# A change to a kernel

A Trainium2 kernel in Tile for eight cores. Each change is traced through the code before it is run; then its result is given, and at the end why.

## The inputs

From the reference program:

~~~python
kernel_name = 'mk_recurrent_d1_jaxref_r8_742706'
~~~

The reference program's inputs, by name, type and shape, before any split over the cores:

~~~text
L0_attn_hidden_states: bfloat16 [4, 512, 256]
L0_attn_in_proj_w: bfloat16 [1344, 256]
L0_attn_conv_w: bfloat16 [768, 4]
L0_attn_conv_b: bfloat16 [768]
L0_attn_dt_bias: bfloat16 [64]
L0_attn_A_log: bfloat16 [64]
L0_attn_D: bfloat16 [64]
L0_attn_norm_w: bfloat16 [512]
L0_attn_out_proj_w: bfloat16 [256, 512]
L0_ffn_w_gate_up: bfloat16 [2048, 256]
L0_ffn_w_proj: bfloat16 [256, 1024]
~~~

## The kernel

This version passes the check below.

~~~python
import numpy as np
import ml_dtypes
import concourse.bass as bass
from concourse import mybir
BF = mybir.dt.bfloat16
F32 = mybir.dt.float32
ACT = mybir.ActivationFunctionType
OP = mybir.AluOpType
AX = mybir.AxisListType
G8 = [list(range(8))]
A8 = ("core_a", "core_b", "hbm")
def input_shard_spec():
    return {
        "L0_attn_hidden_states": (("core_a", "core_b"), None, None),
        "L0_ffn_w_gate_up": (A8, None),
        "L0_ffn_w_proj": (None, A8),
    }
LV = (64, 32, 16, 8, 4, 2)
def _decay_masks():
    k = np.arange(128)[:, None]
    s = np.arange(128)[None, :]
    c = [k > s]
    for m in LV[1:]:
        c.append((k > s) & (s % (2 * m) < m) & (k < 2 * m * (s // (2 * m)) + m))
    c.append((k == s + 1) & (s % 2 == 0))
    r = []
    for m in LV:
        t = np.arange(128)
        t = t[t % (2 * m) >= m][None, :]
        r.append((k >= 2 * m * (t // (2 * m)) + m) & (k <= t))
    r.append(k <= s)
    return np.concatenate(c + r, 1).astype(ml_dtypes.bfloat16)
def _pair_masks():
    s = np.arange(128)[:, None]
    t = np.arange(128)[None, :]
    c = [(s == t)]
    for m in LV[1:] + (1,):
        c.append((s // (2 * m) == t // (2 * m)) & (s % (2 * m) < m) & (t % (2 * m) >= m))
    return np.concatenate(c, 1).astype(ml_dtypes.bfloat16)
def kernel(tc, ins, outs):
    nc = tc.nc
    x_d = ins["L0_attn_hidden_states"]
    win_d = ins["L0_attn_in_proj_w"]
    cw_d = ins["L0_attn_conv_w"]
    cb_d = ins["L0_attn_conv_b"]
    out = outs[0]
    dm_d = nc.inline_tensor(_decay_masks(), name="dm_tab")
    pm_np = _pair_masks()
    pm_d = nc.inline_tensor(np.ascontiguousarray(pm_np[:, 128:]), name="pm_tab")
    id_np = np.concatenate([pm_np[:, :128], np.zeros((128, 1)), np.ones((128, 1))], 1).astype(ml_dtypes.bfloat16)
    id_d = nc.inline_tensor(id_np, name="id_tab")
    with tc.sbuf_pool(name="sb", bufs=1) as sb, tc.psum_pool(name="ps", bufs=4) as pp:
        def T(shape, dt, name):
            return sb.tile(shape, dt, name=name)
        def PS(shape=(128, 512), dt=F32, tag="pt"):
            return pp.tile(list(shape), dt, name=tag, tag=tag)
        wall = T([128, 8, 512], BF, "wall")
        wpj = T([128, 8, 256], BF, "wpj")
        Sall = T([128, 8, 512], BF, "Sall")
        oall = [T([128, 8, 256], BF, f"oall{b}") for b in range(2)]
        with tc.manual_schedule():
            def load_w(eng, dst, g, q):
                eng.dma_start(
                    out=dst[64 * q:64 * q + 64, :, :],
                    in_=win_d[512 * g:512 * g + 512, :].rearrange("(h k q) d -> q h k d", k=4, q=2)[q],
                )
            xt = T([128, 4, 256], BF, "xt")
            nc.sync.dma_start(out=xt[:], in_=x_d[0].rearrange("(b p) d -> p b d", p=128))
            nc.scalar.preload_act_table_set("natural_log_exp_and_others")
            cwx = T([128, 4, 4], BF, "cwx")
            cwB = T([128, 2, 4], BF, "cwB")
            idt = T([128, 130], BF, "idt")
            nc.scalar.dma_start(out=idt[:], in_=id_d[:, :])
            winB = T([64, 5, 256], BF, "winB")
            winX = T([128, 4, 256], BF, "winX")
            winG = T([128, 4, 256], BF, "winG")
            nc.sync.dma_start(out=winB[:], in_=win_d[1024:1344, :].rearrange("(k p) d -> p k d", p=64))
            for q in range(2):
                nc.scalar.dma_start(out=cwx[64 * q:64 * q + 64], in_=cw_d[0:512, :].rearrange("(h k q) i -> q h k i", k=4, q=2)[q])
            load_w(nc.sync, winX, 1, 0)
            load_w(nc.gpsimd, winX, 1, 1)
            nc.gpsimd.dma_start(out=cwB[:], in_=cw_d[512:768, :].rearrange("(k p) i -> p k i", p=128))
            alog = T([128, 64], BF, "alog")
            nc.gpsimd.dma_start(out=alog[:], in_=ins["L0_attn_A_log"][:].unsqueeze(0).broadcast_to([128, 64]))
            dtb = T([1, 64], BF, "dtb")
            nc.gpsimd.dma_start(out=dtb[:], in_=ins["L0_attn_dt_bias"][:].unsqueeze(0))
            cbr = T([1, 768], BF, "cbr")
            nc.gpsimd.dma_start(out=cbr[:], in_=cb_d[:].unsqueeze(0))
            load_w(nc.sync, winG, 0, 0)
            load_w(nc.sync, winG, 0, 1)
            fw = T([128, 12, 64], BF, "fw")
            nc.sync.dma_start(out=fw[:, 0:8, :], in_=ins["L0_ffn_w_gate_up"].rearrange("(r p) (g e) -> p r g e", p=128, e=64))
            nc.sync.dma_start(out=fw[:, 8:12, :], in_=ins["L0_ffn_w_proj"].rearrange("(r p) (g e) -> p r g e", p=128, e=64))
            dm = T([128, 1408], BF, "dm")
            nc.sync.dma_start(out=dm[:], in_=dm_d[:, :])
            dsk = T([128, 64], BF, "dsk")
            nc.gpsimd.dma_start(out=dsk[:], in_=ins["L0_attn_D"][:].unsqueeze(0).broadcast_to([128, 64]))
            wout = T([128, 2, 512], BF, "wout")
            nc.sync.dma_start(out=wout[:], in_=ins["L0_attn_out_proj_w"].rearrange("(r p) c -> p r c", p=128))
            pm = T([128, 768], BF, "pm")
            nc.sync.dma_start(out=pm[:], in_=pm_d[:, :])
            nw = T([128, 512], BF, "nw")
            nc.gpsimd.dma_start(out=nw[:], in_=ins["L0_attn_norm_w"][:].unsqueeze(0).broadcast_to([128, 512]))
            with tc.collective(replica_groups=G8, shared_outs=[wall[:], wpj[:], Sall[:], oall[0][:], oall[1][:]], sems=5) as cc:
                _body(nc, tc, sb, T, PS, cc, locals())
def _body(nc, tc, sb, T, PS, cc, L):
    (xt, idt, winB, winX, winG, cwx, cwB, dtb, alog, cbr, dm, fw, dsk, pm, wout, nw, wall, wpj, Sall, oall, out) = (
        L[n] for n in "xt idt winB winX winG cwx cwB dtb alog cbr dm fw dsk pm wout nw wall wpj Sall oall out".split())
    sem_w, sem_p, sem_s, sem_0, sem_1 = cc.sems
    V, P, A = nc.vector, nc.gpsimd, nc.scalar
    ident = idt[:, 0:128]
    def bc(ap, n):
        return ap.unsqueeze(1).broadcast_to([128, n, 64])
    def ph(ap):
        return ap.rearrange("s b (p h) -> s b p h", h=64)
    def ph1(ap):
        return ap.rearrange("s (p h) -> s p h", h=64)
    def wb(w2):
        return w2.unsqueeze(2).broadcast_to([128, 2, 8, 64])
    ep = T([128, 4], F32, "ep")
    V.memset(ep[:, 0:1], 1e-5)
    V.memset(ep[:, 1:2], float(np.finfo(np.float32).eps))
    mh = T([128, 2], F32, "mh")
    V.memset(mh[:], -0.5)
    ones = T([128, 256], BF, "ones")
    V.memset(ones[:], 1.0)
    def warm(n, tag="pt"):
        pwm = PS(tag=tag)
        for _ in range(n):
            nc.tensor.matmul(pwm[:, 0:256], lhsT=ones[:, 0:128], rhs=ones[:], start=True, stop=True)
    warm(14)
    pid_v = V.partition_id()
    half_v = pid_v % 2
    prv = nc.s_assert_within(pid_v - half_v, 0, 7)
    own = [nc.s_assert_within(half_v * 2 + b, 0, 3) for b in range(2)]
    st = T([128, 3, 6], F32, "st")
    mv = T([128, 3, 2], F32, "mv")
    def xown(b):
        return xt[:, bass.ds(own[b], 1), :].rearrange("p a d -> p (a d)") if b < 2 else xt[:, 1, :]
    for b in range(3):
        V.bn_stats(out=st[:, b, :], in_=xown(b))
    for b in range(3):
        V.bn_aggr(out=mv[:, b, :], in_=st[:, b, :])
    cwf = T([128, 6, 4], F32, "cwf")
    dgB = T([128, 2, 4, 128], BF, "dgB")
    dgX = [T([128, 4, 128], BF, f"dgX{k}") for k in range(4)]
    def diag(eng, k, i):
        o = dgB[:, k - 4, i, :] if k >= 4 else dgX[k][:, i, :]
        eng.tensor_scalar(out=o, in0=ident, scalar1=cwf[:, k, i:i + 1], scalar2=None, op0=OP.mult)
    rl = T([128, 3], F32, "rl")
    rs = T([128, 3], F32, "rs")
    A.activation(out=rl[:], in_=mv[:, :, 1], func=ACT.Ln, bias=ep[:, 0:1])
    A.activation(out=rs[:], in_=rl[:], func=ACT.Exp, scale=-0.5)
    flag = T([128, 1], F32, "flag")
    V.tensor_copy(flag[:], idt[:, bass.ds(128 + half_v, 1)])
    P.tensor_copy(cwf[:, 0:4], cwx[:])
    V.tensor_copy(cwf[:, 4:6], cwB[:])
    for i in range(2):
        diag(V, 5, i)
    xn = T([128, 3, 256], BF, "xn")
    rsh = T([128, 1], F32, "rsh")
    V.tensor_tensor(out=rsh[:], in0=rs[:, 2:3], in1=flag[:], op=OP.mult)
    for b in range(3):
        V.tensor_scalar(out=xn[:, b, :], in0=xown(b), scalar1=mv[:, b, 0:1], scalar2=rsh[:] if b == 2 else rs[:, b:b + 1], op0=OP.subtract, op1=OP.mult)
    for k, i in ((5, 2), (5, 3)):
        diag(V, k, i)
    for k in (3, 2):
        for i in range(4):
            diag(P, k, i)
    winT = T([128, 2, 512], BF, "winT")
    wgT = T([128, 2, 512], BF, "wgT")
    winBT = T([128, 2, 320], BF, "winBT")
    xnT = T([128, 2, 260], BF, "xnT")
    def copy(eng, out, in_):
        if eng is A:
            A.copy(out=out, in_=in_)
        else:
            eng.tensor_copy(out, in_)
    def w_tr(src, m, n, tag="pt"):
        pt = PS((128, 2, 512), BF, tag)
        for k in range(n):
            for kd in range(2):
                nc.tensor.transpose(pt[:, kd, m * k:m * k + m], src[:, k, kd * 128:kd * 128 + 128], ident[0:m, 0:m])
        return pt
    ptB = w_tr(winB, 64, 5)
    A.copy(out=winBT[:], in_=ptB[:, :, 0:320])
    ptX = w_tr(winX, 128, 4)
    pz = PS((128, 2, 64), tag="py")
    pbc = PS((128, 2, 256), tag="py")
    for j in range(2):
        nc.tensor.matmul(pbc[:, j, :], lhsT=cbr[0:1, 512 + 128 * j:640 + 128 * j], rhs=ones[0:1, :], start=j == 0, stop=False)
    pt = PS((128, 2, 512), BF)
    for b in range(2):
        for kd in range(2):
            nc.tensor.transpose(pt[:, kd, b * 128:b * 128 + 128], xn[:, b, kd * 128:kd * 128 + 128], ident)
    for kd in range(2):
        nc.tensor.transpose(pt[:, kd, 256:288], xn[96:128, 2, kd * 128:kd * 128 + 128], ident[96:128, 96:128])
    nc.tensor.matmul(pz[:], lhsT=ones[0:1, 0:128], rhs=dtb[0:1, :].unsqueeze(1).broadcast_to([1, 2, 64]), start=True, stop=False)
    V.tensor_copy(xnT[:, :, 4:260], pt[:, :, 0:256])
    V.tensor_copy(xnT[:, :, 1:4], pt[:, :, 285:288])
    A.copy(out=winT[:], in_=ptX[:])
    pcx = []
    for b in range(2):
        px = PS(tag="py")
        nc.tensor.matmul(px[:], lhsT=ones[0:1, 0:128], rhs=cbr[0:1, 0:512].rearrange("o (h p) -> o p h", p=8), start=True, stop=False)
        pcx.append(px)
    eA = T([128, 64], F32, "eA")
    A.activation(out=eA[:], in_=alog[:], func=ACT.Exp)
    for k, i in ((4, 0), (4, 1), (4, 2), (4, 3)):
        diag(V, k, i)
    for b in range(2):
        for kd in range(2):
            nc.tensor.matmul(pz[:, b, :], lhsT=xnT[:, kd, 4 + 128 * b:132 + 128 * b], rhs=winBT[:, kd, 256:320], start=False, stop=b == 1 and kd == 1)
    az = T([128, 2, 64], F32, "az")
    A.activation(out=az[:], in_=pz[:], func=ACT.Abs)
    ez = T([128, 2, 64], F32, "ez")
    A.activation(out=ez[:], in_=az[:], func=ACT.Exp, scale=-1.0)
    lz = T([128, 2, 64], F32, "lz")
    A.activation(out=lz[:], in_=ez[:], func=ACT.Ln, bias=1.0)
    xbB = T([128, 2, 260], BF, "xbB")
    xbX = T([128, 4, 260], BF, "xbX")
    pxk = {}
    def proj(k):
        px = pxk[k] = PS()
        for kd in range(2):
            lhsT = winBT[:, kd, 128 * (k - 4):128 * (k - 3)] if k >= 4 else winT[:, kd, 128 * k:128 * k + 128]
            nc.tensor.matmul(px[:, 0:259], lhsT=lhsT, rhs=xnT[:, kd, 1:260], start=kd == 0, stop=kd == 1)
    def proj_out(k, eng):
        copy(eng, xbB[:, k - 4, 1:260] if k >= 4 else xbX[:, k, 1:260], pxk[k][:, 0:259])
    proj(5)
    proj(4)
    for k in range(4):
        proj(k)
    proj_out(5, V)
    for k in range(4):
        proj_out(k, A)
    A.preload_act_table_set("exp_and_others")
    dtf = T([128, 2, 64], F32, "dtf")
    dt = T([128, 2, 64], BF, "dt")
    dA = T([128, 2, 2, 64], BF, "dA")
    proj_out(4, V)
    V.scalar_tensor_tensor(out=dtf[:], in0=pz[:], scalar=0.0, in1=lz[:], op0=OP.max, op1=OP.add)
    for q in range(2):
        V.scalar_tensor_tensor(out=dA[:, :, q, :], in0=dtf[:], scalar=-1.0, in1=bc(eA[:], 2), op0=OP.mult, op1=OP.mult)
    P.tensor_scalar(out=dt[:], in0=dtf[:], scalar1=0.125, scalar2=None, op0=OP.mult)
    for i in range(4):
        diag(V, 0, i)
    for i in range(4):
        diag(V, 1, i)
    wop = T([128, 2, 512], BF, "wop")
    def wop_part(r):
        P.tensor_tensor(out=wop[:, r, :].rearrange("m (p h) -> m p h", h=64), in0=wout[:, r, :].rearrange("m (h p) -> m p h", p=8), in1=nw[:].rearrange("m (h p) -> m p h", p=8), op=OP.mult)
    dskh = T([128, 64], BF, "dskh")
    P.tensor_scalar(out=dskh[:], in0=dsk[:], scalar1=0.5, scalar2=None, op0=OP.mult)
    for r in range(2):
        wop_part(r)
    BCt = [T([128, 256], BF, f"BC{j}") for j in range(2)]
    def conv_bc(j):
        for i in range(4):
            nc.tensor.matmul(pbc[:, j, :], lhsT=dgB[:, j, i, :], rhs=xbB[:, j, 1 + i:257 + i], start=False, stop=i == 3 and j == 0)
    conv_bc(1)
    conv_bc(0)
    xs = T([128, 2, 512], BF, "xs")
    thX = T([128, 2, 512], F32, "thX")
    def conv_x(b):
        for k in range(4):
            for i in range(4):
                nc.tensor.matmul(pcx[b][:, 128 * k:128 * k + 128], lhsT=xbX[:, k, 1 + i + 128 * b:129 + i + 128 * b], rhs=dgX[k][:, i, :], start=False, stop=k == 3 and i == 3)
    conv_x(0)
    thB = T([128, 2, 256], F32, "thB")
    dA2 = dA[:, :, 0, :]
    wE = T([128, 2, 2, 64], BF, "wE")
    wL = T([128, 7, 2, 64], BF, "wL")
    sfx = dm[:, 0:128]
    for j in (1, 0):
        A.activation(out=thB[:, j, :], in_=pbc[:, j, :], func=ACT.Tanh, scale=0.5)
    A.activation(out=thX[:, 0, :], in_=pcx[0][:], func=ACT.Tanh, scale=0.5)
    absum = T([128, 12], F32, "absum")
    V.tensor_reduce(out=absum[:], in_=fw[:], axis=AX.X, op=OP.add, apply_absolute_value=True)
    scb = T([128, 12], BF, "scb")
    V.tensor_scalar(out=scb[:], in0=absum[:], scalar1=1.0 / 64, scalar2=1e-8, op0=OP.mult, op1=OP.max)
    rsc = T([128, 12], F32, "rsc")
    V.reciprocal(out=rsc[:], in_=scb[:])
    for j in (1, 0):
        V.scalar_tensor_tensor(out=BCt[j][:], in0=thB[:, j, :], scalar=1.0, in1=pbc[:, j, :], op0=OP.add, op1=OP.mult)
    BT, CT = BCt
    V.scalar_tensor_tensor(out=xs[:, 0, :], in0=thX[:, 0, :], scalar=1.0, in1=pcx[0][:], op0=OP.add, op1=OP.mult)
    qr = T([128, 12, 64], BF, "qr")
    V.tensor_tensor(out=qr[:], in0=fw[:], in1=rsc[:].unsqueeze(2).broadcast_to([128, 12, 64]), op=OP.mult)
    MAGIC = 12582912.0
    qw = T([128, 12, 64], BF, "qw")
    V.tensor_scalar(out=qr[:], in0=qr[:], scalar1=-1.0, scalar2=1.0, op0=OP.max, op1=OP.min)
    V.tensor_scalar(out=qr[:], in0=qr[:], scalar1=MAGIC, scalar2=-MAGIC, op0=OP.add, op1=OP.add)
    P.tensor_tensor(out=qw[:], in0=qr[:], in1=scb[:].unsqueeze(2).broadcast_to([128, 12, 64]), op=OP.mult)
    pw = PS((128, 4, 128))
    nc.tensor.matmul(pw[:, 0, 0:64], lhsT=sfx, rhs=dA[:, 0, 0, :], start=True, stop=False)
    nc.tensor.matmul(pw[:, 0, 0:64], lhsT=ones[:, 0:128], rhs=dA[:, 1, 0, :], start=False, stop=True)
    nc.tensor.matmul(pw[:, 0, 64:128], lhsT=sfx, rhs=dA[:, 1, 0, :], start=True, stop=True)
    nc.tensor.matmul(pw[:, 1, 0:64], lhsT=sfx, rhs=dA[:, 0, 0, :], start=True, stop=True)
    nc.tensor.matmul(pw[:, 1, 64:128], lhsT=ones[:, 0:128], rhs=dA[:, 0, 0, :], start=True, stop=True)
    nc.tensor.matmul(pw[:, 2, :], lhsT=dm[0:64, 0:128], rhs=dA[0:64, :, 0, :], start=True, stop=True)
    nc.tensor.matmul(pw[:, 3, :], lhsT=dm[:, 128:256], rhs=dA2, start=True, stop=True)
    A.activation(out=wE[:], in_=pw[:, 0:2, :].rearrange("p i (b h) -> p i b h", b=2), func=ACT.Exp)
    A.activation(out=wL[:, 0:2], in_=pw[:, 2:4, :].rearrange("p i (b h) -> p i b h", b=2), func=ACT.Exp)
    conv_x(1)
    pb = PS((128, 2, 128), BF)
    for c in range(2):
        nc.tensor.transpose(pb[:, c, :], BT[:, 128 * c:128 * c + 128], ident)
    pg = PS((128, 4, 128))
    nc.tensor.matmul(pg[:, 0:2, :], lhsT=BT[:, 0:128], rhs=CT[:], start=True, stop=True)
    nc.tensor.matmul(pg[:, 2, :], lhsT=BT[:, 128:256], rhs=CT[:, 128:256], start=True, stop=True)
    pw2 = PS((128, 4, 128))
    for j in range(4):
        nc.tensor.matmul(pw2[:, j, :], lhsT=dm[:, 128 * (j + 2):128 * (j + 3)], rhs=dA2, start=True, stop=True)
    pw3 = PS((128, 4, 128))
    nc.tensor.matmul(pw3[:, 0, :], lhsT=dm[:, 768:896], rhs=dA2, start=True, stop=True)
    pwt = []
    for b in range(2):
        p_ = PS(tag="py")
        nc.tensor.matmul(p_[:], lhsT=dA[:, b].rearrange("k q h -> k (q h)"), rhs=dm[:, 896:1408], start=True, stop=True)
        pwt.append(p_)
    ptG = w_tr(winG, 128, 4)
    woT = T([128, 4, 256], BF, "woT")
    def out_w(r):
        pwo = PS((128, 4, 128), BF)
        for k in range(4):
            nc.tensor.transpose(pwo[:, k, :], wop[:, r, 128 * k:128 * k + 128], ident)
        return lambda: A.copy(out=woT[:, :, r * 128:r * 128 + 128], in_=pwo[:])
    out_w0 = out_w(0)
    warm(5)
    Bt = T([128, 2, 128], BF, "Bt")
    xdt = T([128, 2, 512], BF, "xdt")
    XE = T([128, 2, 512], BF, "XE")
    Gs = T([128, 3, 128], BF, "Gs")
    Dx = T([128, 2, 512], BF, "Dx")
    A.activation(out=thX[:, 1, :], in_=pcx[1][:], func=ACT.Tanh, scale=0.5)
    A.copy(out=Bt[:], in_=pb[:])
    V.tensor_tensor(out=ph1(xdt[:, 0, :]), in0=ph1(xs[:, 0, :]), in1=bc(dt[:, 0, :], 8), op=OP.mult)
    V.scalar_tensor_tensor(out=xs[:, 1, :], in0=thX[:, 1, :], scalar=1.0, in1=pcx[1][:], op0=OP.add, op1=OP.mult)
    V.tensor_tensor(out=ph1(XE[:, 0, :]), in0=ph1(xdt[:, 0, :]), in1=bc(wE[:, 0, 0, :], 8), op=OP.mult)
    V.tensor_tensor(out=ph1(xdt[:, 1, :]), in0=ph1(xs[:, 1, :]), in1=bc(dt[:, 1, :], 8), op=OP.mult)
    V.tensor_tensor(out=ph1(XE[:, 1, :]), in0=ph1(xdt[:, 1, :]), in1=bc(wE[:, 0, 1, :], 8), op=OP.mult)
    A.copy(out=Gs[:], in_=pg[:, 0:3, :])
    A.activation(out=wL[:, 2:6], in_=pw2[:].rearrange("p i (b h) -> p i b h", b=2), func=ACT.Exp)
    A.activation(out=wL[:, 6], in_=pw3[:, 0, :].rearrange("p (b h) -> p b h", b=2), func=ACT.Exp)
    ptq = PS((128, 8, 128), BF, "py")
    qf = qw[:].rearrange("p g e -> p (g e)")
    for kd in range(2):
        for r in range(2):
            nc.tensor.transpose(ptq[:, kd * 2 + r, :], qf[:, r * 256 + kd * 128:r * 256 + kd * 128 + 128], ident)
    for r in range(2):
        nc.tensor.transpose(ptq[:, 4 + r, :], qf[:, 512 + r * 128:640 + r * 128], ident)
    wT = []
    for b in range(2):
        w_ = T([128, 512], BF, f"wT{b}")
        A.activation(out=w_[:], in_=pwt[b][:], func=ACT.Exp)
        wT.append(w_)
    A.copy(out=wgT[:], in_=ptG[:])
    out_w0()
    qs = T([128, 768], BF, "qs")
    A.copy(out=qs[:], in_=ptq[:, 0:6, :].rearrange("p a b -> p (a b)"))
    i_w = cc.remote_dma_broadcast_einops(wall[:], qs[:, 0:512], remote_sem=sem_w, repeat="R p f -> S p R f")
    psS = PS()
    for b in range(2):
        nc.tensor.matmul(psS[:], lhsT=Bt[:, b, :], rhs=XE[:, b, :], start=b == 0, stop=b == 1)
    Ss = T([128, 512], BF, "Ss")
    A.copy(out=Ss[:], in_=psS[:])
    i_s = cc.remote_dma_broadcast_einops(Sall[:], Ss[:], remote_sem=sem_s, repeat="R p f -> S p R f")
    i_p = cc.remote_dma_broadcast_einops(wpj[:], qs[:, 512:768], remote_sem=sem_p, repeat="R p f -> S p R f")
    sg = T([128, 4, 256], BF, "sg")
    pgts = []
    for k2 in range(2):
        pgt = PS((128, 2, 256), tag="py")
        for k in range(2):
            for kd in range(2):
                nc.tensor.matmul(pgt[:, k, :], lhsT=wgT[:, kd, 256 * k2 + 128 * k:256 * k2 + 128 * k + 128], rhs=xnT[:, kd, 4:260], start=kd == 0, stop=kd == 1)
        pgts.append(pgt)
    def gate(k2):
        A.activation(out=sg[:, 2 * k2:2 * k2 + 2, :], in_=pgts[k2][:], func=ACT.Silu)
    GM = [T([128, 6, 128], BF, f"GM{b}") for b in range(2)]
    gd = T([128, 2], F32, "gd")
    wD = T([128, 2, 64], BF, "wD")
    junk = T([128, 4, 128], BF, "junk")
    def gmask(eng, b):
        eng.tensor_tensor(out=GM[b][:], in0=Gs[:, 2 * b, :].unsqueeze(1).broadcast_to([128, 6, 128]), in1=pm[:].rearrange("s (m t) -> s m t", t=128), op=OP.mult)
        eng.tensor_tensor_reduce(out=junk[:, b, :], in0=Gs[:, 2 * b, :], in1=ident, scale=1.0, scalar=0.0, op0=OP.mult, op1=OP.add, accum_out=gd[:, b:b + 1])
    X = [T([128, 2, 512], BF, f"X{j}") for j in range(7)]
    def build(j, eng):
        eng.tensor_tensor(out=ph(X[j][:]), in0=ph(xdt[:]), in1=wb(wL[:, j]), op=OP.mult)
    build(6, P)
    Xe = T([128, 512], BF, "Xe")
    gmask(V, 0)
    build(0, V)
    build(1, V)
    gmask(V, 1)
    for b in range(2):
        V.scalar_tensor_tensor(out=wD[:, b, :], in0=dt[:, b, :], scalar=gd[:, b:b + 1], in1=dskh[:], op0=OP.mult, op1=OP.add)
        P.tensor_tensor(out=ph1(Dx[:, b, :]), in0=ph1(xs[:, b, :]), in1=bc(wD[:, b, :], 8), op=OP.mult)
    P.tensor_tensor(out=ph1(Xe[:]), in0=ph1(xdt[:, 0, :]), in1=bc(wE[:, 1, 0], 8), op=OP.mult)
    def tsel(ap, m):
        return ap.rearrange("p k (n j) -> p k n j", j=2 * m)[:, :, :, m:2 * m]
    tt = {}
    def level_pair(j2, b):
        pj = PS((128, 2, 4, 64))
        for i in range(2):
            j = 2 * j2 + i
            m = LV[j]
            for k in range(4):
                if j == 0:
                    nc.tensor.matmul(pj[:, i, k, :], lhsT=X[0][0:64, b, 128 * k:128 * k + 128], rhs=Gs[0:64, 2 * b, 64:128], start=True, stop=True)
                else:
                    rhs = GM[b][:, j - 1, :].rearrange("s (n j) -> s n j", j=2 * m)[:, :, m:2 * m]
                    nc.tensor.matmul(pj[:, i, k, :].rearrange("c (n j) -> c n j", j=m), lhsT=X[j][:, b, 128 * k:128 * k + 128], rhs=rhs, start=True, stop=True)
        ev = sb.tile([128, 2, 4, 64], BF, name="ev", bufs=4)
        A.copy(out=ev[:], in_=pj[:])
        return ev
    def scale_pair(j2, b, ev):
        t_ = T([128, 2, 4, 64], BF, f"tt{j2}{b}")
        V.tensor_tensor(out=t_[:], in0=ev[:], in1=wT[b][:, 128 * j2:128 * j2 + 128].rearrange("c (i t) -> c i t", i=2).unsqueeze(2).broadcast_to([128, 2, 4, 64]), op=OP.mult)
        tt[j2, b] = t_
    hT = T([128, 8, 256], BF, "hT")
    hsq = T([128, 8, 256], BF, "hsq")
    def ffn(mm, mid=None):
        pga, pup = PS((128, 2, 256)), PS((128, 2, 256))
        for src, dst in ((mm, pga), (4 + mm, pup)):
            for j in range(2):
                for kd in range(2):
                    nc.tensor.matmul(dst[:, j, :], lhsT=wall[:, src, kd * 256 + j * 128:kd * 256 + j * 128 + 128], rhs=xnT[:, kd, 4:260], start=kd == 0, stop=kd == 1)
        u = sb.tile([128, 2, 256], BF, name="u", bufs=2)
        A.activation(out=u[:], in_=pga[:], func=ACT.Silu)
        if mid:
            mid()
        h_ = hT[:, 2 * mm:2 * mm + 2, :]
        V.tensor_tensor(out=h_, in0=u[:], in1=pup[:], op=OP.mult)
        (V if mm == 3 else P).tensor_tensor(out=hsq[:, 2 * mm:2 * mm + 2, :], in0=h_, in1=h_, op=OP.mult)
    cc.wait_inc(sem_w, i_w, acquire=[wall[:]])
    cc.wait_inc(sem_s, i_s, acquire=[Sall[:]])
    cc.wait_inc(sem_p, i_p, acquire=[wpj[:]])
    pys = {}
    def y_first(b):
        py = pys[b] = PS((128, 4, 128), tag="py")
        for k in range(4):
            ck = slice(128 * k, 128 * k + 128)
            nc.tensor.matmul(py[:, k, :], lhsT=Dx[:, b, ck], rhs=ident, start=k == 0, stop=False)
            nc.tensor.matmul(py[:, k, :].rearrange("c (n j) -> c n j", j=2)[:, :, 1], lhsT=X[6][:, b, ck], rhs=GM[b][:, 5, :].rearrange("s (n j) -> s n j", j=2)[:, :, 1], start=False, stop=False)
    def y_add(j2, b):
        for j in (2 * j2, 2 * j2 + 1):
            nc.tensor.matmul(tsel(pys[b][:], LV[j]), lhsT=ident, rhs=tt[j2, b][:, j % 2].rearrange("c k (n j) -> c k n j", j=LV[j]), start=False, stop=False)
    A.preload_act_table_set("silu_and_others")
    gate(0)
    ev00 = level_pair(0, 0)
    ev01 = level_pair(0, 1)
    build(2, V)
    build(3, V)
    scale_pair(0, 0, ev00)
    scale_pair(0, 1, ev01)
    warm(3)
    ev10 = level_pair(1, 0)
    ev11 = level_pair(1, 1)
    build(4, V)
    build(5, V)
    gate(1)
    scale_pair(1, 0, ev10)
    scale_pair(1, 1, ev11)
    out_w1 = out_w(1)
    ffn(0)
    out_w1()
    ev20 = level_pair(2, 0)
    ev21 = level_pair(2, 1)
    scale_pair(2, 0, ev20)
    scale_pair(2, 1, ev21)
    ffn(1)
    y_first(0)
    y_add(0, 0)
    y_add(1, 0)
    Sp = T([128, 2, 512], BF, "Sp")
    V.tensor_scalar(out=Sp[:, 0, :], in0=Sall[:, bass.ds(prv, 1), :].rearrange("p a f -> p (a f)"), scalar1=flag[:, 0:1], scalar2=None, op0=OP.mult)
    ffn(2)
    V.tensor_tensor(out=ph1(Sp[:, 1, :]), in0=ph1(Sp[:, 0, :]), in1=bc(wE[:, 1, 1], 8), op=OP.mult)
    y_first(1)
    y_add(0, 1)
    y_add(1, 1)
    y_add(2, 0)
    y_add(2, 1)
    t0 = []
    for b in range(2):
        p0 = PS((128, 4, 128))
        for k in range(4):
            ck = slice(128 * k, 128 * k + 128)
            nc.tensor.matmul(p0[:, k, :], lhsT=Sp[:, b, ck], rhs=CT[:, 128 * b:128 * b + 128], start=True, stop=b == 0)
            if b == 1:
                nc.tensor.matmul(p0[:, k, :], lhsT=Xe[:, ck], rhs=Gs[:, 1, :], start=False, stop=True)
        t_ = T([128, 4, 128], BF, f"t0{b}")
        V.tensor_tensor(out=t_[:], in0=p0[:], in1=wT[b][:, 384:512].unsqueeze(1).broadcast_to([128, 4, 128]), op=OP.mult)
        t0.append(t_)
    hgs = []
    def y_out(b):
        nc.tensor.matmul(pys[b][:], lhsT=ident, rhs=t0[b][:], start=False, stop=True)
        hg = T([128, 4, 128], BF, f"hg{b}")
        V.tensor_tensor(out=hg[:], in0=pys[b][:], in1=sg[:, :, 128 * b:128 * b + 128], op=OP.mult)
        hgs.append(hg)
    ffn(3, lambda: y_out(0))
    y_out(1)
    vv = T([128, 4], F32, "vv")
    iv = T([128, 4], F32, "iv")
    gg = T([128, 2, 256], F32, "gg")
    pq = PS((128, 2, 256))
    pf = [PS((128, 2, 256), tag="py") for b in range(2)]
    def down(ms):
        for b in range(2):
            for m in ms:
                nc.tensor.matmul(pf[b][:, 0, :], lhsT=hT[:, m, 128 * b:128 * b + 128], rhs=wpj[:, m, :], start=m == 0, stop=m == 7)
    def diag_mean(i, src, n, eps):
        V.tensor_tensor_reduce(out=junk[:, i, :], in0=src, in1=ident, scale=1.0 / n, scalar=eps, op0=OP.mult, op1=OP.add, accum_out=vv[:, i:i + 1])
    down(range(6))
    for b in range(2):
        for m in range(8):
            nc.tensor.matmul(pq[:, 0, b:b + 1], lhsT=hsq[:, m, 128 * b:128 * b + 128], rhs=ones[:, 0:1], start=m == 0, stop=m == 7)
    down((6, 7))
    V.tensor_scalar(out=vv[:, 0:2], in0=pq[:, 0, 0:2], scalar1=1.0 / 1024, scalar2=float(np.finfo(np.float32).eps), op0=OP.mult, op1=OP.add)
    P.tensor_tensor(out=iv[:, 0:2], in0=vv[:, 0:2], in1=mh[:], op=OP.pow)
    for b in range(2):
        A.activation(out=gg[:, b, :], in_=pf[b][:, 0, :], func=ACT.Silu, scale=iv[:, b:b + 1])
    pos, t1s = [], []
    def out_a(b):
        pgr = PS((128, 4, 128))
        for k in range(4):
            nc.tensor.matmul(pgr[:, 0, :], lhsT=hgs[b][:, k, :], rhs=hgs[b][:, k, :], start=k == 0, stop=k == 3)
        po = PS((128, 2, 256))
        for k in range(4):
            nc.tensor.matmul(po[:, 0, :], lhsT=hgs[b][:, k, :], rhs=woT[:, k, :], start=k == 0, stop=k == 3)
        diag_mean(2 + b, pgr[:, 0, :], 512, 1e-5)
        P.tensor_tensor(out=iv[:, 2 + b:3 + b], in0=vv[:, 2 + b:3 + b], in1=mh[:, 0:1], op=OP.pow)
        pos.append(po)
    def out_b(b):
        t1 = T([128, 256], F32, f"t1{b}")
        V.tensor_tensor(out=t1[:], in0=pos[b][:, 0, :], in1=gg[:, b, :], op=OP.mult)
        t1s.append(t1)
    def out_c(b):
        o_t = T([128, 256], BF, f"o_t{b}")
        V.scalar_tensor_tensor(out=o_t[:], in0=t1s[b][:], scalar=iv[:, 2 + b:3 + b], in1=xown(b), op0=OP.mult, op1=OP.add)
        sem_o = (sem_0, sem_1)[b]
        i_o = cc.remote_dma_broadcast_einops(oall[b][:], o_t[:], remote_sem=sem_o, repeat="R p f -> S p R f")
        cc.wait_inc(sem_o, i_o, acquire=[oall[b][:]])
        nc.sync.dma_start(out=out.rearrange("b (h t p) d -> p t (b h) d", p=128, t=2, h=2)[:, b], in_=oall[b][:])
    out_a(0)
    out_b(0)
    out_a(1)
    out_c(0)
    out_b(1)
    out_c(1)
~~~

## The check

Each version is built for the chip and then run in the instruction-level simulator with its race detector on. The run must end, and the outputs must be finite and agree with the reference within bounds. A version can fail by a data race, a semaphore race, a deadlock, NaN or inf, wrong values, a read of memory that it has not written, or a refusal by the build. The simulator fills memory that was never written with NaN and refuses most reads of bytes that still belong to an earlier tile. Tile gives a tile its slot at its first write; tiles of one tag take their slots in the order in which the code first writes them, while other ready work may be reordered; a deadlock over slots is found when the kernel is built.

## Change 1, to the kernel above

~~~diff
--- before.py
+++ after.py
@@ -2,6 +2,8 @@
 import ml_dtypes
 import concourse.bass as bass
 from concourse import mybir
+from concourse.libnrt import CoreAddress
+from concourse.replica_groups import get_dma_mask_from_physical, logical_to_physical_core_id
 BF = mybir.dt.bfloat16
 F32 = mybir.dt.float32
 ACT = mybir.ActivationFunctionType
@@ -16,6 +18,19 @@
         "L0_ffn_w_proj": (None, A8),
     }
 LV = (64, 32, 16, 8, 4, 2)
+def _route(arm, rank):
+    base = arm.logical - arm.logical % 8
+    src = logical_to_physical_core_id(arm.logical, arm.pa.node_id)
+    dst = logical_to_physical_core_id(base + rank, arm.pa.node_id)
+    a = CoreAddress.from_physical(dst)
+    return {"pid": a.pnc, "routing_id": a.rid, "dma_engine_mask": get_dma_mask_from_physical(src, dst)}
+def _gather_inc(arm):
+    base = arm.logical - arm.logical % 8
+    dst = logical_to_physical_core_id(base, arm.pa.node_id)
+    return sum(
+        get_dma_mask_from_physical(logical_to_physical_core_id(base + r, arm.pa.node_id), dst).bit_count()
+        for r in range(8)
+    )
 def _decay_masks():
     k = np.arange(128)[:, None]
     s = np.arange(128)[None, :]
@@ -540,8 +555,11 @@
         o_t = T([128, 256], BF, f"o_t{b}")
         V.scalar_tensor_tensor(out=o_t[:], in0=t1s[b][:], scalar=iv[:, 2 + b:3 + b], in1=xown(b), op0=OP.mult, op1=OP.add)
         sem_o = (sem_0, sem_1)[b]
-        i_o = cc.remote_dma_broadcast_einops(oall[b][:], o_t[:], remote_sem=sem_o, repeat="R p f -> S p R f")
-        cc.wait_inc(sem_o, i_o, acquire=[oall[b][:]])
+        for arm in tc.SwitchCoreId(engines=[mybir.EngineType.Pool], n=128):
+            rank = arm.logical % 8
+            cc.remote_dma(oall[b][:, rank, :], o_t[:], remote_sem=sem_o, **_route(arm, 0))
+            if rank == 0:
+                cc.wait_inc(sem_o, _gather_inc(arm), acquire=[oall[b][:]])
         nc.sync.dma_start(out=out.rearrange("b (h t p) d -> p t (b h) d", p=128, t=2, h=2)[:, b], in_=oall[b][:])
     out_a(0)
     out_b(0)
~~~

### Trace

1. The hunks in order.
   - Imports: `CoreAddress`, `get_dma_mask_from_physical` and `logical_to_physical_core_id`. They touch no buffer.
   - `_route(arm, rank)`: returns `pid`, `routing_id` and a DMA engine mask for a send from this arm's core to core `base + rank`.
   - `_gather_inc(arm)`: sums the mask bit counts for the eight sends into core `base`.
   - `out_c(b)`: the broadcast of `o_t` into `oall[b]` and the wait on every core become a Pool switch on core id with 128 arms. Each arm sends `o_t` into slot `rank` of `oall[b]` on rank 0. Only the rank 0 arm waits. The semaphores stay `sem_0` and `sem_1`, and the output DMA after the switch is unchanged.

2. The shapes come first. `oall[b]` is `T([128, 8, 256], BF, ...)`, so `oall[b][:, rank, :]` is [128, 256] bf16, or 512 bytes per partition. `o_t` is [128, 256] bf16. For `rank` 0, 3 and 7 the element offsets are 0, 768 and 1792, and the last slot ends at 2048, the row's length. Nothing runs out of bounds. Dtype and shape agree, and both ends lie in SBUF. No new tile is allocated, so the space total does not move.

3. Does `arm.logical % 8` name the slot that the broadcast used? The old einops pattern `"R p f -> S p R f"` put the sender's rank on the eight-long axis. With one group `list(range(8))`, logical core 5 has `base = 0` and `rank = 5`. In an arm for logical core 13, `base = 8` and `rank = 5`, again eight consecutive cores. The slots are distinct, so on rank 0 the eight writes do not overlap. The output pattern `p t (b h) d` then reads the slots in the same order.

4. Does the rank 0 wait count agree with what arrives? `_route(arm, 0)` uses the mask from the sender's physical core to the physical core of `base`. `_gather_inc` adds the bit counts of those same eight masks, the self-send included. If each engine in a mask posts one increment, the sum is exactly the final value. The Trainium skill says each participating engine's last descriptor is a strongly ordered +1 that lands only after that engine's data, so reaching the full sum means all slots have landed. How `remote_dma` turns a mask into increments is not printed, nor is the unit `wait_inc` expects. The formula is consistent on the printed lines.

5. Can a different increment meet the wait? `sem_o = (sem_0, sem_1)[b]` gives each half its own semaphore, and each is used once. `sem_w`, `sem_s` and `sem_p` belong to the three earlier broadcasts. For `b = 0` the rank 0 arm waits for all eight sends on `sem_0`. For `b = 1` it does so on `sem_1`. Since the wait asks for the sum of all increments, no subset can satisfy it. On cores 1 to 7 nobody increments these semaphores and nobody waits on them, so no hang arises there.

6. Can rank 0 wait for ever? Every arm issues its send before the `if rank == 0:` line, so rank 0's own send is queued before its wait. The other ranks reach their sends without waiting for rank 0 at this stage. Their earlier waits are on the three broadcasts, which all eight cores have issued. Pool on rank 0 blocks in `out_c(0)`, and the later Pool work, the second switch for `b = 1`, follows it. `out_a(1)`, with its Pool `pow`, is placed before `out_c(0)`. No other core needs rank 0's second send before it can issue its own first one. No cycle appears.

7. Are the operands legal for Pool? `o_t` is written by VectorE in SBUF, and the send reads SBUF. No PSUM operand enters. The neighbour on VectorE is `scalar_tensor_tensor` writing `o_t`, and Tile orders the send after that write. `o_t0` and `o_t1` have distinct names, so the second half cannot overwrite a source still being sent.

8. Who writes `oall[b]` before the output DMA reads it? The reader is outside the switch: `nc.sync.dma_start(out=out.rearrange(...)[:, b], in_=oall[b][:])`. It has no rank condition, so all eight cores run it over all eight slots.
   - Rank 0: slots 0 to 7 are written by the eight sends, and the wait with `acquire=[oall[b][:]]` stands before the read.
   - Rank 3: its arm issues a send whose address comes from `_route(arm, 0)`, so the bytes land in rank 0's SBUF. No core sends to rank 3, because the destination rank is the constant 0 in every arm. The printed kernel has no memset, copy or load into `oall`.
   - Rank 7: the same. Seven of eight cores read 8 x 512 = 4096 bytes per partition that nothing filled, for each half.

9. Could earlier data stand in those bytes? `oall0` and `oall1` come from a pool with `bufs=1` and have their own names, so they share no slot with another tag. Nothing wrote them under another name. The simulator therefore holds NaN there, and the DMA copies it into that core's `out`. Builder tracking would likely not object. The bytes sent are physically elsewhere.

10. Does anything show that only rank 0's output counts? `input_shard_spec` describes inputs only. The replaced line gave every core the full result, and every core stored it. How outputs are gathered for the comparison is not printed. If only rank 0 were looked at, the NaN copies would go unnoticed and rank 0's values would be right by steps 3 to 6. The check's text says the outputs must be finite and that reads of unwritten memory fail, and the printed lines break that on seven cores.

11. Weighing: slots, counts, semaphores and Pool order hold on rank 0. The certain fault is that cores 1 to 7 store `oall[0]` and `oall[1]` without any write having reached them, and this holds on every schedule. It should show as NaN in those cores' `out`; a report as a read of unwritten memory is the near alternative. The remaining doubt is whether the outputs of cores other than 0 are looked at. The forecast is failure by NaN.

Verdict before the run: it produces NaN or inf (chance of passing: 32 in 100).

### Result

The version read memory that it had not written, or went out of bounds.

~~~text
concourse.bass_interp.WorkerFailure: Worker process crashed during simulation: 3 (exit code 1), 4 (exit code 1), 5 (exit code 1), 6 (exit code 1), 7 (exit code 1), 8 (exit code 1)
Worker 3 raised RuntimeError: Attempt to read data for sbuf tensor oall0_103 (id: 9) accessed memory that's uninitialized
(The other workers' errors are in this exception's `raised`, and on stderr.)
~~~

## Why change 1 failed

Another version passed the same check. Against the failing version:

~~~diff
--- before.py
+++ after.py
@@ -79,6 +79,8 @@
                     out=dst[64 * q:64 * q + 64, :, :],
                     in_=win_d[512 * g:512 * g + 512, :].rearrange("(h k q) d -> q h k d", k=4, q=2)[q],
                 )
+            for b in range(2):
+                nc.vector.memset(oall[b][:].rearrange("p r f -> p (r f)").bitcast(F32), 0.0)
             xt = T([128, 4, 256], BF, "xt")
             nc.sync.dma_start(out=xt[:], in_=x_d[0].rearrange("(b p) d -> p b d", p=128))
             nc.scalar.preload_act_table_set("natural_log_exp_and_others")
~~~

The fault lies in the pair `cc.remote_dma(oall[b][:, rank, :], o_t[:], remote_sem=sem_o, **_route(arm, 0))` and the unconditional `nc.sync.dma_start(out=..., in_=oall[b][:])`. Every arm passes destination rank 0, so all eight slots land in rank 0's SBUF. The old broadcast filled `oall[b]` on every core; that is what protected the same output DMA in the passing kernel. Now the other seven cores read 8 x 512 = 4096 bytes per partition that nothing wrote, first for `oall0`.

The rule that decides it is the message's: "accessed memory that's uninitialized", for `oall0_103`. It does not name the reading instruction, but the `b = 0` output DMA is the only one in the code that reads `oall[0]`. It lists six workers, 3 to 8, and does not say why not seven.

The repair's loop `nc.vector.memset(oall[b][:]...bitcast(F32), 0.0)` writes those bytes on every core. It only silences the check: seven cores now store zeros, and only rank 0's copy holds the result. That this version passed suggests that the other copies are not compared.

On a chip, by the code, the seven cores would store leftover bytes into their own `out` (not run). That harms only a consumer of those copies, so mainly the checker objects.

The trace in hindsight. The forecast named the wrong failure, NaN, though its cause was right. Step 8 decided it: no core sends to ranks 1 to 7, yet all read.

Steps 9 and 11 are false in "the DMA copies it into that core's `out`" and "It should show as NaN": the simulator refused the read itself.

Step 6 is false in "Pool on rank 0 blocks in `out_c(0)`": `cc.wait_inc` executes nothing by default, and later accesses to `oall[b]` wait. For the same reason step 1's "Only the rank 0 arm waits" and step 5's "the rank 0 arm waits for all eight sends" are false: that arm only declares the count.

Step 5 is false in "nobody increments these semaphores and nobody waits on them": the read after the join waits for the largest arm's count, and the join pads the others.

Step 4's count rested on unprinted lines. Step 10's doubt is settled: the read alone fails the run.

To carry over. When a broadcast becomes a send to one core, check every unconditional later read of the destination on the cores that no longer receive anything; where nothing else has written those bytes, the simulator refuses such a DMA read before any output is compared.
